# A change to a kernel

A Trainium2 kernel in raw Bass. Each change is traced through the code before it is run; then its result is given, and at the end why.

## The inputs

The reference program's inputs, by name, type and shape:

~~~text
x: float32 [4, 1024, 512]
ctx_1024: float32 [4, 1024, 512]
L0_xattn_Wq: float32 [512, 512]
L0_xattn_Wk: float32 [512, 512]
L0_xattn_Wv: float32 [512, 512]
L0_xattn_bv: float32 [512]
L0_xattn_Wo: float32 [512, 512]
L0_xattn_bo: float32 [512]
L0_ffn_controller: float32 [512, 32, 4]
L0_ffn_f1: float32 [512, 32, 4, 32]
L0_ffn_bias: float32 [32, 4, 32]
L0_ffn_f2: float32 [32, 4, 32, 512]
~~~

## The kernel

This version passes the check below. Parts that the changes do not touch are left out, as marked.

~~~python
from contextlib import ExitStack
import concourse.bass as bass
from concourse import mybir
F32 = mybir.dt.float32
F32R = mybir.dt.float32r
BF16 = mybir.dt.bfloat16
ALU = mybir.AluOpType
ACT = mybir.ActivationFunctionType
AX = mybir.AxisListType
P = 128
B, S, D = 4, 1024, 512
H, HD = 16, 32
HG = 4
NG = H // HG
T = B * S
CH = 512
NCH = T // CH
KD = D // P
TT = CH // P
E, ES = 32, 4
NE = E * ES
F = 32
GT = E
NGR = T // GT
E4 = NE // 4
EPS = 1e-5
# ... lines 27 to 30 left out
def scratch(nc):
    m = Plan()
    m.q_hi = nc.dram_tensor("q_hi", (NG, P, T), F32).ap()
    m.q_lo = nc.dram_tensor("q_lo", (NG, P, T), F32).ap()
    m.k_hi = nc.dram_tensor("k_hi", (NG, P, T), F32).ap()
    m.k_lo = nc.dram_tensor("k_lo", (NG, P, T), F32).ap()
    m.v = nc.dram_tensor("v_rows", (T, D), F32).ap()
# ... lines 38 to 43 stand in the diff
def project(nc, a, m):
    with ExitStack() as ctx:
        def sb(name, shape, dt):
            return ctx.enter_context(nc.sbuf_tensor(name, shape, dt))
        def sem(name):
            return ctx.enter_context(nc.semaphore(name))
        w_raw = sb("w_raw", [P, 3, KD, D], F32)
# ... lines 51 to 53 left out
        ident = sb("ident", [P, P], F32)
        x_in = sb("x_in", [P, TT, D], F32)
        xn = sb("xn", [P, TT, D], F32)
# ... lines 57 to 66 left out
        stats = sb("stats", [P, TT, 6], F32)
        mv = sb("mv", [P, TT, 2], F32)
        ve = sb("ve", [P, TT], F32)
        sd = sb("sd", [P, TT], F32)
        r0 = sb("r0", [P, TT], F32)
        r1 = sb("r1", [P, TT], F32)
        r2 = sb("r2", [P, TT], F32)
        rstd = sb("rstd", [P, TT], F32)
        gate = sb("gate", [P, 1], F32)
        bank = ctx.enter_context(nc.psum_tensor("p1_bank", [P, 8, 512], F32))
# ... lines 77 to 81 left out
        x_loaded = sem("x_loaded")
# ... lines 83 to 85 left out
        chain = sem("chain")
# ... lines 87 to 89 left out
        hi_done = sem("hi_done")
        lo_done = sem("lo_done")
# ... lines 92 to 101 left out
        CHAIN = 8
# ... lines 103 to 178 left out
                def link(c, n, ins):
                    ins.then_inc(chain, 1)
                    dve.wait_ge(chain, c * CHAIN + n)
# ... lines 182 to 295 left out
def attend(nc, a, m):
    NIT = B * NG
    ST = S // P
    SLOTS = 3
# ... lines 300 to 307 left out
    EARLY = len(CHUNKS)
# ... lines 309 to 317 left out
    INVERT = {2: 1, 7: 0}
    DIVIDE = {4: 1, 8: 0}
# ... lines 320 to 348 left out
    RINGS = {}
    with ExitStack() as ctx:
        def sb(name, shape, dt):
            return ctx.enter_context(nc.sbuf_tensor(name, shape, dt))
        def sem(name):
            return ctx.enter_context(nc.semaphore(name))
        ks = [sb(f"k_stack{i}", [P, HG, S], F32R) for i in range(SLOTS)]
# ... lines 356 to 361 left out
        ident = sb("ident2", [P, P], F32)
# ... lines 363 to 374 left out
        bank = ctx.enter_context(nc.psum_tensor("p2_bank", [P, 8, 512], F32))
        SR, MR = 3, 3
        SB, MX, OB, DB = 0, 3, 6, 7
        const_in = sem("const_in")
# ... lines 379 to 432 left out
        def load(eng, it):
            done = loaded[it % SLOTS]
            load_q(eng, it, 0, done)
            load_k(eng, it, slice(0, S), done)
            load_q(eng, it, 1, done)
            load_v(eng, it)
        with nc.Block() as block:
# ... lines 440 to 559 left out
                def take(it, half):
                    act.wait_ge(step_done, it * NS + (4 if half == 0 else NS))
                    if it > 0:
                        act.wait_ge(divided, it * 2 + half - 1)
                    act.copy(o_sb[:, half], bank[:, OB]).then_inc(o_read, 1)
                    act.copy(d_sb[:, half], bank[:, DB]).then_inc(o_read, 1)
# ... lines 566 to 586 left out
            def _(pe):
# ... lines 588 to 641 left out
                def sums(k):
                    c0, w = SPAN[k][0] - CH * STEPS[k][0], SPAN[k][1]
                    for h in range(HG):
                        mm = pe.matmul(bank[h * HD:(h + 1) * HD, DB, c0:c0 + w], ones[:],
                                       pt[:, k % 2, h, 0:w], start=(k in (0, 4)), stop=(k in (3, NS - 1)),
                                       tile_position=(0, h * HD), skip_group_check=True)
# ... lines 648 to 666 left out
                pe.wait_ge(row_ready, SLOTS)
                for h in range(HG):
                    score(0, 0, h)
                for it in range(NIT):
                    for k in range(NS):
# ... lines 672 to 706 stand in the diff
        ve = sb("ve3", [P, 1], F32)
        sd = sb("sd3", [P, 1], F32)
        r0 = sb("r03", [P, 1], F32)
        r1 = sb("r13", [P, 1], F32)
        rstd = sb("rstd3", [P, 1], F32)
# ... lines 712 to 728 stand in the diff
        attended = sem("attended")
        x2_done = sem("x2_done")
# ... lines 731 to 738 stand in the diff
        tie_done = sem("tie_done")
# ... lines 740 to 1039 stand in the diff
    NJG = E4 // JG
    NK = DC * NJG
    NT = T // P
    UT = 4
    NU = NT // UT
    GQ = P // GT
    RAW = 3
    RING = 3
    YR = 3
    XR = 4
    TB = 6
    with ExitStack() as ctx:
        def sb(name, shape, dt):
            return ctx.enter_context(nc.sbuf_tensor(name, shape, dt))
        def sem(name):
            return ctx.enter_context(nc.semaphore(name))
        in_hi = sb("in_hi", [P, E4, NGR], F32R)
        in_lo = sb("in_lo", [P, E4, NGR], F32R)
        raw = sb("f2_raw", [P, RAW, 4, JG, P], F32)
# ... lines 1059 to 1062 left out
        pick = sb("pick_in", [P, NT, P], F32)
        x2 = sb("x2_in", [P, XR, UT, P], F32)
        ident = sb("ident4", [P, P], F32)
        bank = ctx.enter_context(nc.psum_tensor("p4_bank", [P, 8, 512], F32))
        ident_in = sem("ident4_in")
        raw_in = [sem(f"f2_in{i}") for i in range(RAW)]
# ... lines 1069 to 1071 left out
        in_hi_done = sem("in_hi_done")
        in_lo_done = sem("in_lo_done")
# ... lines 1074 to 1078 left out
        turned = sem("y_turned")
        rows_a = sem("y_rows_a")
        rows_v = sem("y_rows_v")
        summed = sem("summed")
# ... lines 1083 to 1087 left out
        with nc.Block() as block:
            @block.sync
            def _(sp):
# ... lines 1091 to 1120 left out
                for i in range(XR):
                    sp.wait_ge(stored[i], 16 * (DC * NU // XR))
            @block.gpsimd
            def _(pool):
                for k in range(NK):
                    pool.wait_ge(w_hi_done, k + 1)
                    if k >= RING:
                        pool.wait_ge(made, k - RING + 1)
                    pool.tensor_tensor(w_lo[:, k % RING], raw[:, k // 4 % RAW, k % 4], w_hi[:, k % RING].bitcast(F32),
                                       ALU.subtract).then_inc(w_lo_done, 1)
# ... lines 1131 to 1137 stand in the diff
                        act.wait_ge(made, k - RING + 1)
                    act.copy(w_hi[:, k % RING], raw[:, k // 4 % RAW, k % 4]).then_inc(w_hi_done, 1)
                def keep(k):
                    act.wait_ge(made, k + 1)
                    for q in (0, 2):
                        es = q * E4 + k % NJG * JG
                        act.copy(y_t[:, :, es:es + JG],
                                 bank[:, k % 2 * 4 + q].rearrange("p (e g) -> p g e", e=JG)).then_inc(kept_a, 1)
                def rows(v):
                    for n in (0, 2):
                        t = v * UT + n
                        act.wait_ge(turned, t + 1)
                        if n == 0 and v >= YR:
                            act.wait_ge(summed, v - YR + 1)
                        act.copy(y[:, v % YR, n * GQ:(n + 1) * GQ].rearrange("p g d -> p (g d)"),
                                 bank[:, t % NT % TB]).then_inc(rows_a, 1)
                for k in range(RING):
                    values_hi(k)
                    weight_hi(k)
                for c in range(DC):
                    for g in range(NJG):
                        k = c * NJG + g
                        if c == 0 and g + RING < NJG:
                            values_hi(g + RING)
                        keep(k)
                        if k + RING < NK:
                            weight_hi(k + RING)
                    for u in range(NU):
                        rows(c * NU + u)
            @block.vector
# ... lines 1168 to 1176 stand in the diff
                        es = q * E4 + k % NJG * JG
                        dve.tensor_copy(y_t[:, :, es:es + JG],
                                        bank[:, k % 2 * 4 + q].rearrange("p (e g) -> p g e", e=JG)).then_inc(kept_v, 1)
                def rows(v):
                    for n in (1, 3):
                        t = v * UT + n
                        dve.wait_ge(turned, t + 1)
                        if n == 1 and v >= YR:
                            dve.wait_ge(summed, v - YR + 1)
                        dve.tensor_copy(y[:, v % YR, n * GQ:(n + 1) * GQ].rearrange("p g d -> p (g d)"),
                                        bank[:, t % NT % TB]).then_inc(rows_v, 1)
                def add(v):
                    dve.wait_ge(x_in[v % XR], 16 * (v // XR + 1))
                    dve.wait_ge(summed, v + 1)
# ... lines 1191 to 1206 left out
            def _(pe):
# ... lines 1208 to 1238 left out
                def combine(c, u):
# ... lines 1240 to 1246 left out
                    for n in range(UT):
                        for g in range(GQ):
                            mm = pe.matmul(bank[g * GT:(g + 1) * GT, TB + u % 2, n * P:(n + 1) * P],
                                           pick[:, u * UT + n, g * GT:(g + 1) * GT], y[:, v % YR, n * GQ + g],
                                           start=True, stop=True, tile_position=(0, g * GT))
                    mm.then_inc(summed, 1)
                for c in range(DC):
# ... lines 1254 to 1258 left out
                    pe.wait_ge(kept_v, (c + 1) * NJG * 2)
                    turn(c, 0)
                    turn(c, 1)
                    for u in range(NU):
# ... lines 1263 to 1277 stand in the diff
        return np.ascontiguousarray(np.asarray(x))
    i = inputs
    ctx = arr(i["ctx_1024"])
    r = np.arange(P)
    ban = np.where(r[:, None] >= r[None, :], np.float32(MASKED), np.float32(0))
    ban0 = ban.copy()
    ban0[0, 0] = 0.0
    out = {
# ... lines 1286 to 1291 left out
        "bv": arr(i["L0_xattn_bv"]),
        "bo": arr(i["L0_xattn_bo"]),
        "controller": arr(i["L0_ffn_controller"]).reshape(D, NE),
        "f1": arr(i["L0_ffn_f1"]).reshape(D, NE * F),
        "bias_col": arr(arr(i["L0_ffn_bias"]).reshape(4, E4, F).transpose(0, 2, 1)).reshape(P, E4),
        "f2": arr(arr(i["L0_ffn_f2"]).reshape(4, E4, F, KD, P).transpose(0, 2, 3, 1, 4)).reshape(P, KD, E4, P),
# ... lines 1298 to 1304 stand in the diff
    import numpy as np
    import concourse.bacc as bacc
    from concourse.bass_utils import run_bass_kernel_spmd
    nc = bacc.Bacc("TRN2", target_bir_lowering=False, num_devices=1)
# ... lines 1309 to 1316 left out
~~~

## The check

Each version is built for the chip and then run in the instruction-level simulator with its race detector on. The run must end, and the outputs must be finite and agree with the reference within bounds. A version can fail by a data race, a semaphore race, a deadlock, NaN or inf, wrong values, a read of memory that it has not written, or a refusal by the build. The simulator fills memory that was never written with NaN and refuses most reads of bytes that still belong to an earlier tile. The race detector takes semaphore waits and drains, with what follows from them, as order. Queue order serves between TensorE's matmuls and transposes, except in the row-tile case below; on another engine it does not order a compute instruction's write after an earlier compute instruction's read, whatever the distance. It also counts as data races, when nothing orders them, two engines on one PSUM bank and 32-partition quadrant, reads included; two matmuls from different row tiles of one tiling mode into one bank and quadrant; and two Pool instructions in which different Q7 cores both read or both write the same 16 partitions, the cores being counted from each operand's start partition. A wait on an engine's compute instruction covers its earlier compute instructions. Most reads of SBUF or PSUM bytes last written under another tensor's name are refused, padding included.

## Change 1, to the kernel above

~~~diff
--- before.py
+++ after.py
@@ -38,6 +38,7 @@
     m.o = nc.dram_tensor("o_t", (NG, P, T), F32).ap()
     m.pick = nc.dram_tensor("pick_rows", (T // P, NE, P), F32).ap()
     m.x2 = nc.dram_tensor("x_mid", (T, D), F32).ap()
+    m.xn = nc.dram_tensor("x_mid_norm", (T, D), F32).ap()
     return m
 def held(eng, value):
     return value if isinstance(value, int) else eng.snap(value)
@@ -672,35 +673,30 @@
                         full_width(it, k)
                         values(it, k)
                         sums(k)
-def dispatch(nc, a, m, inner):
-    NT = S // P
-    GB = S // GT
+def route(nc, a, m, pick_tok):
+    NT = T // P
     GQ = P // GT
     CHAIN = 7
+    XR = 3
+    MID, END = 2, 3
     with ExitStack() as ctx:
         def sb(name, shape, dt):
             return ctx.enter_context(nc.sbuf_tensor(name, shape, dt))
         def sem(name):
             return ctx.enter_context(nc.semaphore(name))
-        f1 = sb("f1_sb", [P, KD, NE * F], F32)
-        disp = sb("disp_t", [P, KD, NE, GB], F32)
-        wo_raw = disp[:, 0, 0:NE // 2].rearrange("p e g -> p (e g)").rearrange("p (k n) -> p k n", k=KD)
+        wo_raw = sb("wo_raw", [P, KD, D], F32)
         wo_hi = sb("wo_hi", [P, KD, D], F32R)
         wo_lo = sb("wo_lo", [P, KD, D], F32R)
         ctl = sb("ctl", [P, KD, NE], F32)
         bo_row = sb("bo_row", [P, D], F32)
-        bias = sb("bias_sb", [P, E4], F32)
         ident = sb("ident3", [P, P], F32)
         tie = sb("tie", [P, GT], F32)
-        blocks = sb("blocks3", [P, GQ], F32)
-        o_raw = sb("o_raw", [P, 2, KD, P], F32)
-        o_hi = sb("o_hi", [P, 2, KD, P], F32R)
-        o_lo = sb("o_lo", [P, 2, KD, P], F32R)
-        xb = sb("xb", [P, 2, D], F32)
-        x2 = sb("x2", [P, 2, D], F32)
-        xn = sb("xn3", [P, D], F32)
-        xn_hi = sb("xn_hi", [P, 2, D], F32R)
-        xn_lo = sb("xn_lo", [P, 2, D], F32R)
+        o_raw = sb("o_raw", [P, XR, KD, P], F32)
+        o_hi = sb("o_hi", [P, XR, KD, P], F32R)
+        o_lo = sb("o_lo", [P, XR, KD, P], F32R)
+        xb = sb("xb", [P, XR, D], F32)
+        x2 = sb("x2", [P, XR, D], F32)
+        xn = sb("xn3", [P, XR, D], F32)
         xn_t = sb("xn_t", [P, 2, KD, P], F32)
         stats = sb("stats3", [P, 6], F32)
         mv = sb("mv3", [P, 2], F32)
@@ -712,17 +708,16 @@
         gate = sb("gate3", [P, 1], F32)
         logits = sb("logits", [P, P], F32)
         best = sb("best", [P, GQ], F32)
-        pick_t = sb("pick_t", [P, 2, P], F32)
-        pick = sb("pick", [P, 2, GQ, NE], F32R)
+        pick_t = sb("pick_t", [P, XR, P], F32)
         bank = ctx.enter_context(nc.psum_tensor("p3_bank", [P, 8, 512], F32))
-        A, TB, LB, DB, EB, FB = 0, 2, 3, 4, 5, (7, 4)
+        A, TB, LB, DB = 0, 2, 4, 6
         const_in = sem("c3_in")
-        f1_in = sem("f1_in")
         wo_split = sem("wo_split")
-        o_loaded = [sem(f"o_loaded{i}") for i in range(2)]
-        x_loaded = [sem(f"x3_loaded{i}") for i in range(2)]
-        x2_stored = [sem(f"x2_stored{i}") for i in range(2)]
-        pick_stored = [sem(f"pick_stored{i}") for i in range(2)]
+        o_loaded = [sem(f"o_loaded{i}") for i in range(XR)]
+        x_loaded = [sem(f"x3_loaded{i}") for i in range(XR)]
+        x2_stored = [sem(f"x2_stored{i}") for i in range(XR)]
+        xn_stored = [sem(f"xn_stored{i}") for i in range(XR)]
+        pick_stored = [sem(f"pick_stored{i}") for i in range(XR)]
         o_hi_done = sem("o_hi_done")
         o_lo_done = sem("o_lo_done")
         xb_done = sem("xb_done")
@@ -731,8 +726,6 @@
         chain = sem("chain3")
         sd_done = sem("sd3_done")
         xn_done = sem("xn3_done")
-        xn_hi_done = sem("xn3_hi_done")
-        xn_lo_done = sem("xn3_lo_done")
         turned = sem("turned")
         xn_t_done = sem("xn_t_done")
         routed = sem("routed")
@@ -740,300 +733,302 @@
         best_done = sem("best_done")
         pick_t_done = sem("pick_t_done")
         pick_turned = sem("pick_turned")
-        pick_done = sem("pick_done")
+        pick_kept = sem("pick_kept")
+        o_src = m.o.rearrange("g p (i s) -> i p g s", s=P)
+        x_src = a.x.rearrange("b s d -> (b s) d").rearrange("(i p) d -> i p d", p=P)
+        x2_dst = m.x2.rearrange("(i p) d -> i p d", p=P)
+        xn_dst = m.xn.rearrange("(i p) d -> i p d", p=P)
+        with nc.Block() as block:
+            @block.sync
+            def _(sp):
+                sp.dma_start(wo_raw[:], a.wo_t.rearrange("(k p) n -> p k n", p=P)).then_inc(const_in, 16)
+                def load(i):
+                    if i >= XR:
+                        sp.wait_ge(o_lo_done, i - XR + 1)
+                    sp.dma_start(o_raw[:, i % XR], o_src[i]).then_inc(o_loaded[i % XR], 16)
+                    if i >= XR:
+                        sp.wait_ge(x2_done, i - XR + 1)
+                    sp.dma_start(xb[:, i % XR], x_src[i]).then_inc(x_loaded[i % XR], 16)
+                load(0)
+                for dst, src in ((bo_row[:], a.bo.unsqueeze(0).broadcast_to([P, D])),
+                                 (ident[:], a.ident), (ctl[:], a.controller.rearrange("(k p) n -> p k n", p=P)),
+                                 (tie[:], a.tie_row.unsqueeze(0).broadcast_to([P, GT]))):
+                    sp.dma_start(dst, src).then_inc(const_in, 16)
+                for i in range(1, NT):
+                    load(i)
+            @block.gpsimd
+            def _(pool):
+                pool.wait_ge(const_in, 16 * 5)
+                for i in range(NT):
+                    pool.wait_ge(o_hi_done, i + 1)
+                    if i >= XR:
+                        pool.wait_ge(attended, i - XR + 1)
+                    pool.tensor_tensor(o_lo[:, i % XR], o_raw[:, i % XR], o_hi[:, i % XR].bitcast(F32),
+                                       ALU.subtract).then_inc(o_lo_done, 1)
+                    pool.wait_ge(x_loaded[i % XR], (i // XR) * 16 + 16)
+                    pool.tensor_tensor(xb[:, i % XR], xb[:, i % XR], bo_row[:], ALU.add).then_inc(xb_done, 1)
+            @block.scalar
+            def _(act):
+                act.wait_ge(const_in, 16 * 5)
+                act.copy(wo_hi[:], wo_raw[:]).then_inc(wo_split, 1)
+                def o_part(i):
+                    act.wait_ge(o_loaded[i % XR], (i // XR) * 16 + 16)
+                    if i >= XR:
+                        act.wait_ge(attended, i - XR + 1)
+                    act.copy(o_hi[:, i % XR], o_raw[:, i % XR]).then_inc(o_hi_done, 1)
+                o_part(0)
+                o_part(1)
+                for s in range(NT + END):
+                    mid, end = s - MID, s - END
+                    if s + 2 < NT:
+                        o_part(s + 2)
+                    if 0 <= mid < NT:
+                        act.wait_ge(turned, mid + 1)
+                        if mid >= 2:
+                            act.wait_ge(routed, mid - 1)
+                        act.copy(xn_t[:, mid % 2], bank[:, TB + mid % 2]).then_inc(xn_t_done, 1)
+                    if s < NT:
+                        act.wait_ge(chain, s * CHAIN + 3)
+                        act.activation(sd[:], ve[:], ACT.Sqrt).then_inc(sd_done, 1)
+                        act.dma_start(x2_dst[s], x2[:, s % XR]).then_inc(x2_stored[s % XR], 16)
+                    if 0 <= end:
+                        act.wait_ge(pick_turned, end + 1)
+                        act.copy(pick_tok[:, end], bank[:, DB + end % 2, 0:NE]).then_inc(pick_kept, 1)
+                        act.dma_start(m.pick[end], pick_t[:, end % XR]).then_inc(pick_stored[end % XR], 16)
+                    if s < NT:
+                        act.wait_ge(xn_done, s + 1)
+                        act.dma_start(xn_dst[s], xn[:, s % XR]).then_inc(xn_stored[s % XR], 16)
+                for u in range(XR):
+                    n = len(range(u, NT, XR))
+                    act.wait_ge(x2_stored[u], 16 * n)
+                    act.wait_ge(xn_stored[u], 16 * n)
+                    act.wait_ge(pick_stored[u], 16 * n)
+            @block.vector
+            def _(dve):
+                dve.wait_ge(const_in, 16 * 5)
+                dve.wait_ge(wo_split, 1)
+                dve.tensor_tensor(wo_lo[:], wo_raw[:], wo_hi[:].bitcast(F32), ALU.subtract).then_inc(wo_split, 1)
+                def link(i, n, ins):
+                    ins.then_inc(chain, 1)
+                    dve.wait_ge(chain, i * CHAIN + n)
+                grouped = "p (g t) -> p g t"
+                def choose(i):
+                    dve.wait_ge(routed, i + 1)
+                    if i > 0:
+                        dve.wait_ge(pick_t_done, i)
+                    dve.tensor_tensor(logits[:].rearrange(grouped, g=GQ),
+                                      bank[:, LB + i % 2, 0:P].rearrange(grouped, g=GQ),
+                                      tie[:].unsqueeze(1).broadcast_to([P, GQ, GT]),
+                                      ALU.add).then_inc(tie_done, 1)
+                    dve.wait_ge(tie_done, i + 1)
+                    dve.tensor_reduce(best[:], logits[:].rearrange(grouped, g=GQ), AX.X,
+                                      ALU.max).then_inc(best_done, 1)
+                    if i >= XR:
+                        dve.wait_ge(pick_stored[i % XR], (i // XR) * 16)
+                        dve.wait_ge(pick_turned, i - XR + 1)
+                    dve.wait_ge(best_done, i + 1)
+                    dve.tensor_tensor(pick_t[:, i % XR].rearrange(grouped, g=GQ),
+                                      logits[:].rearrange(grouped, g=GQ),
+                                      best[:].unsqueeze(2).broadcast_to([P, GQ, GT]),
+                                      ALU.is_equal).then_inc(pick_t_done, 1)
+                def normalize(i):
+                    dve.wait_ge(attended, i + 1)
+                    dve.wait_ge(xb_done, i + 1)
+                    if i >= XR:
+                        dve.wait_ge(x2_stored[i % XR], (i // XR) * 16)
+                    dve.tensor_tensor(x2[:, i % XR], bank[:, A + i % 2], xb[:, i % XR],
+                                      ALU.add).then_inc(x2_done, 1)
+                    dve.wait_ge(x2_done, i + 1)
+                    link(i, 1, dve.bn_stats(stats[:], x2[:, i % XR]))
+                    dve.memset(gate[:], 0.0)
+                    link(i, 2, dve.bn_aggr(mv[:], stats[:]))
+                    dve.tensor_scalar(ve[:], mv[:, 1:2], EPS, None, ALU.add).then_inc(chain, 1)
+                def apply(i):
+                    dve.wait_ge(sd_done, i + 1)
+                    link(i, 4, dve.reciprocal(r0[:], sd[:]))
+                    link(i, 5, dve.scalar_tensor_tensor(r1[:], r0[:], r0[:, 0:1], ve[:], ALU.mult, ALU.mult))
+                    link(i, 6, dve.tensor_scalar(r1[:], r1[:], -0.5, 1.5, ALU.mult, ALU.add))
+                    link(i, 7, dve.tensor_tensor(rstd[:], r0[:], r1[:], ALU.mult))
+                    if i >= XR:
+                        dve.wait_ge(xn_stored[i % XR], (i // XR) * 16)
+                        dve.wait_ge(turned, i - XR + 1)
+                    dve.tensor_scalar(xn[:, i % XR], x2[:, i % XR], mv[:, 0:1], rstd[:], ALU.subtract,
+                                      ALU.mult).then_inc(xn_done, 1)
+                for s in range(NT + MID):
+                    if s < NT:
+                        normalize(s)
+                    if s >= MID:
+                        choose(s - MID)
+                    if s < NT:
+                        apply(s)
+            @block.tensor
+            def _(pe):
+                pe.wait_ge(wo_split, 2)
+                def project_out(i, ks):
+                    for k in ks:
+                        oh, ol = o_hi[:, i % XR, k], o_lo[:, i % XR, k]
+                        pe.matmul(bank[:, A + i % 2], oh, wo_hi[:, k], start=(k == 0), stop=False)
+                        pe.matmul(bank[:, A + i % 2], oh, wo_lo[:, k], start=False, stop=False)
+                        mm = pe.matmul(bank[:, A + i % 2], ol, wo_hi[:, k], start=False, stop=(k == KD - 1))
+                    return mm
+                for s in range(NT + END):
+                    mid, end = s - MID, s - END
+                    if s < NT:
+                        pe.wait_ge(o_lo_done, s + 1)
+                        if s >= 2:
+                            pe.wait_ge(x2_done, s - 1)
+                        project_out(s, range(0, KD // 2))
+                    if 0 <= mid < NT:
+                        pe.wait_ge(xn_done, mid + 1)
+                        if mid >= 2:
+                            pe.wait_ge(xn_t_done, mid - 1)
+                        for k in range(KD):
+                            mm = pe.transpose(bank[:, TB + mid % 2, k * P:(k + 1) * P], xn[:, mid % XR, k * P:(k + 1) * P],
+                                              ident[:])
+                        mm.then_inc(turned, 1)
+                    if s < NT:
+                        project_out(s, range(KD // 2, KD)).then_inc(attended, 1)
+                    if 0 <= end:
+                        pe.wait_ge(pick_t_done, end + 1)
+                        if end >= 2:
+                            pe.wait_ge(pick_kept, end - 1)
+                        pe.transpose(bank[:, DB + end % 2, 0:P], pick_t[:, end % XR], ident[:]).then_inc(pick_turned, 1)
+                    if 0 <= mid < NT:
+                        pe.wait_ge(xn_t_done, mid + 1)
+                        if mid >= 2:
+                            pe.wait_ge(tie_done, mid - 1)
+                        for k in range(KD):
+                            mm = pe.matmul(bank[:, LB + mid % 2, 0:P], ctl[:, k], xn_t[:, mid % 2, k],
+                                           start=(k == 0), stop=(k == KD - 1))
+                        mm.then_inc(routed, 1)
+def dispatch(nc, a, m, pick_tok, inner):
+    NT = T // P
+    GQ = P // GT
+    TS = 4
+    SETS = NT // TS
+    EQ = 4
+    NQ = E4 // EQ
+    with ExitStack() as ctx:
+        def sb(name, shape, dt):
+            return ctx.enter_context(nc.sbuf_tensor(name, shape, dt))
+        def sem(name):
+            return ctx.enter_context(nc.semaphore(name))
+        raw = sb("xn_raw", [P, 2, NT, P], F32)
+        x_hi = sb("xn_hi", [P, NT, P], F32R)
+        x_lo = sb("xn_lo", [P, NT, P], F32R)
+        f1 = sb("f1_sb", [P, 2, NE, F], F32)
+        disp = sb("disp_t", [P, NE, NGR], F32)
+        bias = sb("bias_sb", [P, E4], F32)
+        bank = ctx.enter_context(nc.psum_tensor("p3b_bank", [P, 8, 512], F32))
+        bias_in = sem("bias_in")
+        raw_in = [sem(f"xn_raw_in{i}") for i in range(2)]
+        f1_in = [sem(f"f1_in{i}") for i in range(2)]
+        hi_done = sem("xd_hi_done")
+        lo_done = sem("xd_lo_done")
         gathered = sem("gathered")
         taken_a = sem("taken_a")
         taken_v = sem("taken_v")
         hidden = sem("hidden")
-        biased = sem("biased")
-        relued = sem("relued")
-        o_src = m.o.rearrange("g p (i s) -> i p g s", s=P)
-        x_src = a.x.rearrange("b s d -> (b s) d").rearrange("(i p) d -> i p d", p=P)
-        x2_dst = m.x2.rearrange("(i p) d -> i p d", p=P)
+        summed = sem("inner_summed")
+        xn_src = m.xn.rearrange("(i p) (k d) -> k p i d", p=P, d=P)
+        f1_src = a.f1.rearrange("(k p) (e f) -> k p e f", p=P, f=F)
         with nc.Block() as block:
             @block.sync
             def _(sp):
-                for dst, src in ((wo_raw, a.wo_t.rearrange("(k p) n -> p k n", p=P)),
-                                 (ident[:], a.ident), (ctl[:], a.controller.rearrange("(k p) n -> p k n", p=P)),
-                                 (bo_row[:], a.bo.unsqueeze(0).broadcast_to([P, D])),
-                                 (tie[:], a.tie_row.unsqueeze(0).broadcast_to([P, GT])),
-                                 (blocks[:], a.block_cols), (bias[:], a.bias_col)):
-                    sp.dma_start(dst, src).then_inc(const_in, 16)
-                def load(i, n, first):
-                    tile, free = held(sp, i), held(sp, i - 1)
-                    if not (first and n < 2):
-                        sp.wait_ge(o_lo_done, free)
-                    sp.dma_start(o_raw[:, n % 2], o_src[tile]).then_inc(o_loaded[n % 2], 16)
-                    if not (first and n < 2):
-                        sp.wait_ge(x2_done, free)
-                    sp.dma_start(xb[:, n % 2], x_src[tile]).then_inc(x_loaded[n % 2], 16)
-                load(0, 0, True)
-                load(1, 1, True)
-                sp.dma_start(f1[:], a.f1.rearrange("(k p) n -> p k n", p=P)).then_inc(f1_in, 16)
-                for n in range(2, NT):
-                    load(n, n, True)
-                with sp.Fori(1, B) as b:
-                    for n in range(NT):
-                        load(b * NT + n, n, False)
-            def stages(b, n):
-                known = isinstance(b, int)
-                return (not (known and b == B), not (known and b == 0 and n < 1) and not (known and b == B and n > 0),
-                        not (known and b == 0 and n < 2))
+                def load(k):
+                    if k >= 2:
+                        sp.wait_ge(lo_done, (k - 1) * SETS)
+                    for h in range(2):
+                        sp.dma_start(raw[:, k % 2, h * NT // 2:(h + 1) * NT // 2], xn_src[k, :, h * NT // 2:(h + 1) * NT // 2]
+                                     ).then_inc(raw_in[k % 2], 16)
+                    if k >= 2:
+                        sp.wait_ge(hidden, (k - 1) * NQ)
+                    sp.dma_start(f1[:, k % 2], f1_src[k]).then_inc(f1_in[k % 2], 16)
+                load(0)
+                sp.dma_start(bias[:], a.bias_col).then_inc(bias_in, 16)
+                for k in range(1, KD):
+                    load(k)
             @block.gpsimd
             def _(pool):
-                pool.wait_ge(const_in, 16 * 7)
-                def o_part(b, n):
-                    pool.wait_ge(o_hi_done, b * NT + n + 1)
-                    pool.tensor_tensor(o_lo[:, n % 2], o_raw[:, n % 2], o_hi[:, n % 2].bitcast(F32),
-                                       ALU.subtract).then_inc(o_lo_done, 1)
-                def x_part(b, n):
-                    pool.wait_ge(x_loaded[n % 2], (b * (NT // 2) + n // 2) * 16 + 16)
-                    pool.tensor_tensor(xb[:, n % 2], xb[:, n % 2], bo_row[:], ALU.add).then_inc(xb_done, 1)
-                def body(b, first, last):
-                    for n in range(NT):
-                        i = b * NT + n
-                        if n < NT - 1 or not last:
-                            o_part(b + (n + 1) // NT, (n + 1) % NT)
-                            x_part(b + (n + 1) // NT, (n + 1) % NT)
-                        pool.wait_ge(xn_hi_done, i + 1)
-                        if not (first and n < 2):
-                            pool.wait_ge(gathered, (i - 1) * KD)
-                        pool.tensor_tensor(xn_lo[:, n % 2], xn[:], xn_hi[:, n % 2].bitcast(F32),
-                                           ALU.subtract).then_inc(xn_lo_done, 1)
-                o_part(0, 0)
-                x_part(0, 0)
-                body(0, True, False)
-                with pool.Fori(1, B - 1) as b:
-                    body(b, False, False)
-                body(B - 1, False, True)
+                for k in range(KD):
+                    for n in range(SETS):
+                        part = slice(n * TS, (n + 1) * TS)
+                        pool.wait_ge(hi_done, k * SETS + n + 1)
+                        if k > 0:
+                            pool.wait_ge(gathered, (k - 1) * SETS + n + 1)
+                        pool.tensor_tensor(x_lo[:, part], raw[:, k % 2, part], x_hi[:, part].bitcast(F32),
+                                           ALU.subtract).then_inc(lo_done, 1)
+            def rows(n):
+                return (disp[:, :, n * TS * GQ:(n + 1) * TS * GQ].rearrange("p e (t g) -> p e t g", g=GQ),
+                        bank[:, n % 2 * GQ:(n % 2 + 1) * GQ].rearrange("p g (t e) -> p e t g", t=TS))
             @block.scalar
             def _(act):
-                act.wait_ge(const_in, 16 * 7)
-                act.copy(wo_hi[:], wo_raw).then_inc(wo_split, 1)
-                def o_part(b, n, first):
-                    act.wait_ge(o_loaded[n % 2], (b * (NT // 2) + n // 2) * 16 + 16)
-                    if not (first and n < 2):
-                        act.wait_ge(attended, b * NT + n - 1)
-                    act.copy(o_hi[:, n % 2], o_raw[:, n % 2]).then_inc(o_hi_done, 1)
-                def take(b, n, k):
-                    act.wait_ge(gathered, (b * NT + n - 2) * KD + k + 1)
-                    if n == 2 and k == 0 and not (isinstance(b, int) and b == 0):
-                        act.wait_ge(hidden, b * 2)
-                    to = (n - 2) % NT
-                    act.copy(disp[:, k, :, to * GQ:(to + 1) * GQ].rearrange("p e g -> p g e"),
-                             bank[:, EB + k % 2].rearrange("p (g e) -> p g e", g=GQ)).then_inc(taken_a, 1)
-                def slot(b, n, first, last):
-                    i = b * NT + n
-                    head, middle, tail = stages(b, n)
-                    if head and not (last and n == NT - 1):
-                        o_part(b + (n + 1) // NT, (n + 1) % NT, first and n < 1)
-                    if middle:
-                        act.wait_ge(turned, i)
-                        if not (first and n < 3):
-                            act.wait_ge(routed, i - 2)
-                        act.copy(xn_t[:, (n - 1) % 2], bank[:, TB]).then_inc(xn_t_done, 1)
-                    if tail:
-                        take(b, n, 0)
-                    if head:
-                        act.wait_ge(chain, i * CHAIN + 3)
-                        act.activation(sd[:], ve[:], ACT.Sqrt).then_inc(sd_done, 1)
-                    if tail:
-                        take(b, n, 2)
-                        take(b, n, 3)
-                        act.dma_start(m.pick[i - 2], pick_t[:, n % 2]).then_inc(pick_stored[n % 2], 16)
-                    if head:
-                        act.dma_start(x2_dst[i], x2[:, n % 2]).then_inc(x2_stored[n % 2], 16)
-                        act.wait_ge(xn_done, i + 1)
-                        if not (first and n < 2):
-                            act.wait_ge(gathered, (i - 1) * KD)
-                        act.copy(xn_hi[:, n % 2], xn[:]).then_inc(xn_hi_done, 1)
-                o_part(0, 0, True)
-                for n in range(NT):
-                    slot(0, n, True, False)
-                with act.Fori(1, B - 1) as b:
-                    for n in range(NT):
-                        slot(b, n, False, False)
-                for n in range(NT):
-                    slot(B - 1, n, False, True)
-                for n in range(2):
-                    slot(B, n, False, True)
-                for u in range(2):
-                    act.wait_ge(x2_stored[u], 16 * B * NT // 2)
-                    act.wait_ge(pick_stored[u], 16 * B * NT // 2)
+                def high(k, n):
+                    part = slice(n * TS, (n + 1) * TS)
+                    act.wait_ge(raw_in[k % 2], (k // 2) * 32 + 32)
+                    if k > 0:
+                        act.wait_ge(gathered, (k - 1) * SETS + n + 1)
+                    act.copy(x_hi[:, part], raw[:, k % 2, part]).then_inc(hi_done, 1)
+                for n in range(SETS):
+                    high(0, n)
+                for k in range(KD):
+                    for n in range(0, SETS, 2):
+                        act.wait_ge(gathered, k * SETS + n + 1)
+                        if k > 0 and n == 0:
+                            act.wait_ge(hidden, k * NQ)
+                        act.copy(*rows(n)).then_inc(taken_a, 1)
+                        if k + 1 < KD:
+                            high(k + 1, n)
+                    if k + 1 < KD:
+                        for n in range(1, SETS, 2):
+                            high(k + 1, n)
             @block.vector
             def _(dve):
-                dve.wait_ge(const_in, 16 * 7)
-                dve.wait_ge(wo_split, 1)
-                dve.tensor_tensor(wo_lo[:], wo_raw, wo_hi[:].bitcast(F32), ALU.subtract).then_inc(wo_split, 1)
-                def link(i, n, ins):
-                    ins.then_inc(chain, 1)
-                    dve.wait_ge(chain, i * CHAIN + n)
-                grouped = "p (g t) -> p g t"
-                def choose(b, i, n, first):
-                    dve.wait_ge(routed, i - 1)
-                    if not (first and n == 2):
-                        dve.wait_ge(pick_t_done, i - 2)
-                    dve.tensor_tensor(logits[:].rearrange(grouped, g=GQ),
-                                      bank[:, LB, 0:P].rearrange(grouped, g=GQ),
-                                      tie[:].unsqueeze(1).broadcast_to([P, GQ, GT]),
-                                      ALU.add).then_inc(tie_done, 1)
-                    dve.wait_ge(tie_done, i - 1)
-                    dve.tensor_reduce(best[:], logits[:].rearrange(grouped, g=GQ), AX.X,
-                                      ALU.max).then_inc(best_done, 1)
-                    if not (first and n < 4):
-                        dve.wait_ge(pick_stored[n % 2], (b * (NT // 2) + (n - 2) // 2) * 16)
-                        dve.wait_ge(pick_turned, i - 3)
-                    dve.wait_ge(best_done, i - 1)
-                    dve.tensor_tensor(pick_t[:, n % 2].rearrange(grouped, g=GQ),
-                                      logits[:].rearrange(grouped, g=GQ),
-                                      best[:].unsqueeze(2).broadcast_to([P, GQ, GT]),
-                                      ALU.is_equal).then_inc(pick_t_done, 1)
-                    dve.wait_ge(pick_turned, i - 1)
-                    if not (first and n < 4):
-                        dve.wait_ge(gathered, (i - 3) * KD)
-                    dve.tensor_tensor(pick[:, n % 2],
-                                      bank[:, DB, 0:NE].unsqueeze(1).broadcast_to([P, GQ, NE]),
-                                      blocks[:].unsqueeze(2).broadcast_to([P, GQ, NE]),
-                                      ALU.mult).then_inc(pick_done, 1)
-                def slot(b, n, first):
-                    i = b * NT + n
-                    head, _, tail = stages(b, n)
-                    if tail:
-                        choose(b, i, n, first)
-                    if head:
-                        dve.wait_ge(attended, i + 1)
-                        dve.wait_ge(xb_done, i + 1)
-                        if not (first and n < 2):
-                            dve.wait_ge(x2_stored[n % 2], (b * (NT // 2) + n // 2) * 16)
-                        dve.tensor_tensor(x2[:, n % 2], bank[:, A + n % 2], xb[:, n % 2],
-                                          ALU.add).then_inc(x2_done, 1)
-                        dve.wait_ge(x2_done, i + 1)
-                        link(i, 1, dve.bn_stats(stats[:], x2[:, n % 2]))
-                        dve.memset(gate[:], 0.0)
-                        link(i, 2, dve.bn_aggr(mv[:], stats[:]))
-                        dve.tensor_scalar(ve[:], mv[:, 1:2], EPS, None, ALU.add).then_inc(chain, 1)
-                    if tail:
-                        dve.wait_ge(gathered, (i - 2) * KD + 2)
-                        to = (n - 2) % NT
-                        dve.tensor_copy(disp[:, 1, :, to * GQ:(to + 1) * GQ].rearrange("p e g -> p g e"),
-                                        bank[:, EB + 1].rearrange("p (g e) -> p g e", g=GQ)).then_inc(taken_v, 1)
-                    if head:
-                        dve.wait_ge(sd_done, i + 1)
-                        link(i, 4, dve.reciprocal(r0[:], sd[:]))
-                        link(i, 5, dve.scalar_tensor_tensor(r1[:], r0[:], r0[:, 0:1], ve[:], ALU.mult, ALU.mult))
-                        link(i, 6, dve.tensor_scalar(r1[:], r1[:], -0.5, 1.5, ALU.mult, ALU.add))
-                        link(i, 7, dve.tensor_tensor(rstd[:], r0[:], r1[:], ALU.mult))
-                        if not (first and n < 1):
-                            dve.wait_ge(xn_lo_done, i)
-                            dve.wait_ge(turned, i)
-                        dve.tensor_scalar(xn[:], x2[:, n % 2], mv[:, 0:1], rstd[:], ALU.subtract,
-                                          ALU.mult).then_inc(xn_done, 1)
-                    if n == 1 and not first:
-                        layer_one(b)
-                def layer_one(b):
-                    for half in range(2):
-                        es = slice(half * (E4 // 2), (half + 1) * (E4 // 2))
-                        dve.wait_ge(hidden, b * 2 + half - 1)
-                        to = inner[:, es, :].rearrange("p e (b g) -> p b e g", b=B)[:, b - 1]
-                        dve.tensor_tensor(to, bank[:, FB[half]].rearrange("p (e g) -> p e g", g=GB),
-                                          bias[:, es].unsqueeze(2).broadcast_to([P, E4 // 2, GB]),
-                                          ALU.add).then_inc(biased, 1)
-                        dve.wait_ge(biased, b * 2 + half - 1)
-                        dve.tensor_scalar(to, to, 0.0, None, ALU.max).then_inc(relued, 1)
-                for n in range(NT):
-                    slot(0, n, True)
-                with dve.Fori(1, B) as b:
-                    for n in range(NT):
-                        slot(b, n, False)
-                for n in range(2):
-                    slot(B, n, False)
+                dve.wait_ge(bias_in, 16)
+                for k in range(KD):
+                    for n in range(1, SETS, 2):
+                        dve.wait_ge(gathered, k * SETS + n + 1)
+                        if k > 0 and n == 1:
+                            dve.wait_ge(hidden, k * NQ)
+                        dve.tensor_copy(*rows(n)).then_inc(taken_v, 1)
+                    for n in range(NQ):
+                        part = inner[:, n * EQ:(n + 1) * EQ]
+                        got = bank[:, n].rearrange("p (e g) -> p e g", e=EQ)
+                        dve.wait_ge(hidden, k * NQ + n + 1)
+                        if k == 0:
+                            dve.tensor_tensor(part, got, bias[:, n * EQ:(n + 1) * EQ].unsqueeze(2).broadcast_to([P, EQ, NGR]),
+                                              ALU.add).then_inc(summed, 1)
+                        else:
+                            dve.wait_ge(summed, (k - 1) * NQ + n + 1)
+                            dve.tensor_tensor(part, got, part, ALU.add).then_inc(summed, 1)
             @block.tensor
             def _(pe):
-                pe.wait_ge(wo_split, 2)
-                def project_out(n, ks):
-                    for k in ks:
-                        oh, ol = o_hi[:, n % 2, k], o_lo[:, n % 2, k]
-                        pe.matmul(bank[:, A + n % 2], oh, wo_hi[:, k], start=(k == 0), stop=False)
-                        pe.matmul(bank[:, A + n % 2], oh, wo_lo[:, k], start=False, stop=False)
-                        mm = pe.matmul(bank[:, A + n % 2], ol, wo_hi[:, k], start=False, stop=(k == KD - 1))
-                    return mm
-                def gather(i, n, first, ks):
-                    for k in ks:
-                        oldest = first and n == 2
-                        if k == 0 and not oldest:
-                            pe.wait_ge(taken_a, (i - 2) * 3 - 1)
-                        if k == 1 and not oldest:
-                            pe.wait_ge(taken_a, (i - 2) * 3)
-                        if k == 2:
-                            pe.wait_ge(taken_a, (i - 2) * 3 + 1)
-                        if k == 3:
-                            pe.wait_ge(taken_v, i - 1)
-                        out = bank[:, EB + k % 2]
-                        rhs = pick[:, n % 2].rearrange("p g e -> p (g e)")
-                        pe.matmul(out, xn_hi[:, n % 2, k * P:(k + 1) * P], rhs, start=True, stop=False)
-                        pe.matmul(out, xn_lo[:, n % 2, k * P:(k + 1) * P], rhs, start=False,
-                                  stop=True).then_inc(gathered, 1)
-                def slot(b, n, first):
-                    i = b * NT + n
-                    head, middle, tail = stages(b, n)
-                    if head:
-                        pe.wait_ge(o_lo_done, i + 1)
-                        if not (first and n < 2):
-                            pe.wait_ge(x2_done, i - 1)
-                        project_out(n, range(0, KD // 2))
-                    if tail:
-                        pe.wait_ge(pick_t_done, i - 1)
-                        if n == 2 and not first:
-                            pe.wait_ge(biased, b * 2)
-                        if not (first and n == 2):
-                            pe.wait_ge(pick_done, i - 2)
-                        pe.transpose(bank[:, DB, 0:P], pick_t[:, n % 2], ident[:]).then_inc(pick_turned, 1)
-                    if head:
-                        project_out(n, range(KD // 2, KD)).then_inc(attended, 1)
-                    if middle:
-                        pe.wait_ge(xn_done, i)
-                        if not (first and n == 1):
-                            pe.wait_ge(xn_t_done, i - 1)
-                        for k in range(KD):
-                            mm = pe.transpose(bank[:, TB, k * P:(k + 1) * P], xn[:, k * P:(k + 1) * P], ident[:])
-                        mm.then_inc(turned, 1)
-                    if tail:
-                        pe.wait_ge(xn_lo_done, i - 1)
-                        pe.wait_ge(pick_done, i - 1)
-                        gather(i, n, first, (0, 1))
-                    if middle:
-                        pe.wait_ge(xn_t_done, i)
-                        if not (first and n == 1):
-                            pe.wait_ge(tie_done, i - 1)
-                        for k in range(KD):
-                            mm = pe.matmul(bank[:, LB, 0:P], ctl[:, k], xn_t[:, (n - 1) % 2, k],
-                                           start=(k == 0), stop=(k == KD - 1))
-                        mm.then_inc(routed, 1)
-                    if tail:
-                        gather(i, n, first, (2, 3))
-                    if n == 1 and not first:
-                        layer_one(b)
-                def layer_one(b):
-                    pe.wait_ge(f1_in, 16)
-                    pe.wait_ge(taken_a, b * NT * 3)
-                    pe.wait_ge(taken_v, b * NT)
-                    for half in range(2):
-                        for e in range(E4 // 2):
-                            for k in range(KD):
-                                for q in range(4):
-                                    es = q * E4 + half * (E4 // 2) + e
-                                    mm = pe.matmul(bank[q * F:(q + 1) * F, FB[half], e * GB:(e + 1) * GB],
-                                                   f1[:, k, es * F:(es + 1) * F], disp[:, k, es],
-                                                   start=(k == 0), stop=(k == KD - 1), tile_position=(0, q * F),
-                                                   skip_group_check=True)
+                for k in range(KD):
+                    for n in range(SETS):
+                        pe.wait_ge(lo_done, k * SETS + n + 1)
+                        if n >= 2:
+                            pe.wait_ge((taken_a, taken_v)[n % 2], k * SETS // 2 + n // 2)
+                        elif k > 0:
+                            pe.wait_ge(summed, (k - 1) * NQ + (n + 1) * GQ)
+                        for t in range(TS):
+                            i = n * TS + t
+                            for x in (x_hi, x_lo):
+                                for g in range(GQ):
+                                    part = slice(g * GT, (g + 1) * GT)
+                                    mm = pe.matmul(bank[:, n % 2 * GQ + g, t * NE:(t + 1) * NE], x[part, i], pick_tok[part, i],
+                                                   start=x is x_hi, stop=x is x_lo, tile_position=(g * GT, 0))
+                        mm.then_inc(gathered, 1)
+                    pe.wait_ge(f1_in[k % 2], (k // 2) * 16 + 16)
+                    pe.wait_ge(taken_a, (k + 1) * SETS // 2)
+                    pe.wait_ge(taken_v, (k + 1) * SETS // 2)
+                    for n in range(NQ):
+                        for e in range(EQ):
+                            for q in range(4):
+                                es = q * E4 + n * EQ + e
+                                mm = pe.matmul(bank[q * F:(q + 1) * F, n, e * NGR:(e + 1) * NGR],
+                                               f1[:, k % 2, es], disp[:, es], start=True, stop=True,
+                                               tile_position=(0, q * F), skip_group_check=True)
                         mm.then_inc(hidden, 1)
-                for n in range(NT):
-                    slot(0, n, True)
-                with pe.Fori(1, B) as b:
-                    for n in range(NT):
-                        slot(b, n, False)
-                for n in range(2):
-                    slot(B, n, False)
 def expand(nc, a, m, inner):
     DC = D // P
     JG = 4
@@ -1131,7 +1126,8 @@
             @block.scalar
             def _(act):
                 def values_hi(g):
-                    act.copy(in_hi[:, g * JG:(g + 1) * JG], inner[:, g * JG:(g + 1) * JG]).then_inc(in_hi_done, 1)
+                    act.activation(in_hi[:, g * JG:(g + 1) * JG], inner[:, g * JG:(g + 1) * JG],
+                                   ACT.Relu).then_inc(in_hi_done, 1)
                 def weight_hi(k):
                     act.wait_ge(raw_in[k // 4 % RAW], 16 * (k // 4 // RAW + 1))
                     if k >= RING:
@@ -1168,9 +1164,9 @@
             def _(dve):
                 def values_lo(g):
                     dve.wait_ge(in_hi_done, g + 1)
-                    dve.tensor_tensor(in_lo[:, g * JG:(g + 1) * JG], inner[:, g * JG:(g + 1) * JG],
-                                      in_hi[:, g * JG:(g + 1) * JG].bitcast(F32),
-                                      ALU.subtract).then_inc(in_lo_done, 1)
+                    dve.scalar_tensor_tensor(in_lo[:, g * JG:(g + 1) * JG], inner[:, g * JG:(g + 1) * JG], 0.0,
+                                             in_hi[:, g * JG:(g + 1) * JG].bitcast(F32), ALU.max,
+                                             ALU.subtract).then_inc(in_lo_done, 1)
                 def keep(k):
                     dve.wait_ge(made, k + 1)
                     for q in (1, 3):
@@ -1263,15 +1259,14 @@
                         combine(c, u)
                         if u + 2 < NU:
                             turn(c, u + 2)
-def build(nc, a, m, phases=(1, 2, 3, 4)):
-    if 1 in phases:
-        project(nc, a, m)
-    if 2 in phases:
-        attend(nc, a, m)
+def build(nc, a, m):
+    project(nc, a, m)
+    attend(nc, a, m)
     with nc.sbuf_tensor("inner", [P, E4, NGR], F32) as inner:
-        for n, phase in ((3, dispatch), (4, expand)):
-            if n in phases:
-                phase(nc, a, m, inner)
+        with nc.sbuf_tensor("pick_tok", [P, T // P, NE], F32R) as pick_tok:
+            route(nc, a, m, pick_tok)
+            dispatch(nc, a, m, pick_tok, inner)
+        expand(nc, a, m, inner)
 def layout(**inputs):
     import numpy as np
     def arr(x):
@@ -1298,7 +1293,6 @@
         "ident": np.eye(P, dtype=np.float32),
         "mask_st": arr(np.stack([ban.T, ban0.T])),
         "tie_row": np.linspace(0.0, 1e-6, GT, dtype=np.float32),
-        "block_cols": arr((r[:, None] // 32 == np.arange(4)[None, :]).astype(np.float32)),
     }
     return out
 def kernel(**inputs):
~~~

### Trace

**Step 1. The hunks in order.**
- `scratch`: new DRAM `m.xn` (T, D).
- `dispatch` is split. `route` has rings of XR=3, banks A 0-1, TB 2-3, LB 4-5, DB 6-7, new `xn_stored` and `pick_kept`, and output `pick_tok`. The Fori loops are unrolled over NT=32.
- New `dispatch`: `raw` (2 slots), `x_hi`, `x_lo`, `f1` (2 slots), `disp`, all eight banks, semaphores `raw_in`, `f1_in`, `hi_done`, `lo_done`, `gathered`, `taken_a/v`, `hidden`, `summed`.
- `expand`: ReLU moves into `values_hi` (activation) and `values_lo` (max, then subtract).
- `build`: `pick_tok` is scoped around `route` and `dispatch`. `block_cols` is dropped from the layout.

**Step 2. Space in dispatch.** `raw` is 32 KiB, `x_hi` 16, `x_lo` 16, `f1` 32, `disp` 64, `inner` 16, `pick_tok` 16. That is 192 KiB plus 128 bytes of bias, against about 208 KiB usable by the Trainium skill's SBUF page. It fits. `route` is far smaller.

**Step 3. Route, DVE.** Does `normalize(3)` overwrite `x2[:, 0]` while `apply(0)` reads it? `link(1, 1, ...)` waited on a later DVE instruction, which covers that read, and `x2_stored[0]` >= 16 covers the DMA. `mv` is rewritten by `bn_aggr(i+1)` only after `link(i+1, 1, ...)`. `xn[:, 0]` at i=3 waits for `xn_stored[0]` >= 16 and `turned` >= 1. `logits` at i waits for `pick_t_done` >= i. These are ordered.

**Step 4. Route, PE and PSUM.** At s=4, `project_out(4)` writes bank 0 after `x2_done` >= 3, so tile 2's read is over. The transpose for mid=2 writes bank 2 after `xn_t_done` >= 1. The scores for mid=2 write bank 4 after `tie_done` >= 1. The pick transpose for end=2 writes bank 6 after `pick_kept` >= 1. Each wait names the last reader of its bank.

**Step 5. Route, progress.** In slot s, ACT first copies `xn_t` for s-2, then does Sqrt(s), then takes `pick_turned` for s-3. DVE makes `pick_t` for s-3 in its slot s-1, so PE can supply it. At s=33 mid is 31; at s=34 end is 31. The final waits are n = 11, 11, 10 per slot, matching the stores. No cycle appears. `xn_stored` is drained, so `m.xn` is complete before the next block.

**Step 6. Dispatch, gather addressing.** SETS=8 and TS=4. Set n writes banks n%2*4+g from row tile g. Row tile g always takes bank g or 4+g, so two row tiles do not share a bank. The hi matmul has start=True and the lo matmul adds to the same columns; no other start hits that bank between them. `rows(n)` maps (t, g) to group columns n*16+t*4+g, which matches i*4+g.

**Step 7. Bank reuse in dispatch.** Gather n=2 at k=0 waits `taken_a` >= 1; n=3 waits `taken_v` >= 1. Layer one waits `taken_a` and `taken_v` >= 4(k+1). Gather k=1, n=0 waits `summed` >= 4 (banks 0-3) and n=1 waits >= 8. `disp` is rewritten after `hidden` >= 8k. These close.

**Step 8. The hi/lo handshake.** Which part does a given `hi_done` value stand for? The pool waits `pool.wait_ge(hi_done, k * SETS + n + 1)` with n running 0, 1, 2, ... 7. For k=0 ACT runs `for n in range(SETS): high(0, n)`, in the same order, so value n+1 means part n.

For k=1 ACT issues `high(k + 1, n)` inside `for n in range(0, SETS, 2)`, and only afterwards `for n in range(1, SETS, 2)`. The order is parts 0, 2, 4, 6, 1, 3, 5, 7, giving `hi_done` 9, 10, 11, 12, 13, 14, 15, 16.

Pool at k=1:
- n=0 waits 9: part 0 is written. Good.
- n=1 waits 10: parts 0 and 2 are written. Part 1 is not.
- n=2 waits 11: part 2 is covered.
- n=3 waits 12: parts 0, 2, 4, 6. Part 3 is not covered.
- n=5 waits 14: parts 1 and 3 have been added, part 5 has not.
- n=7 waits 16: covered.

**Step 9. Does another wait order part 1?** The pool's other wait at k=1, n=1 is `gathered` >= 2, a product of k=0. The ACT write `high(1, 1)` waits `raw_in[1]` >= 32 and `gathered` >= 2, and follows its copies for n=2, 4, 6 of k=0. None of these waits on the pool's k=1 subtraction, and nothing before the pool's read requires `high(1, 1)`. The pool's read of `x_hi[:, 4:8]` and ACT's write of the same bytes are thus unordered on every schedule. `lo_done` does not help: PE waits `lo_done` >= 10 and then reads `x_hi` part 1, also unordered against `high(1, 1)`. The same holds at k=2 and k=3.

**Step 10. Which symptom?** The old `x_hi` part 1 holds finite k=0 values, so no NaN arises. If the read came early, `x_lo` would be raw(k=1) minus hi(k=0), and values could be wrong too. The bytes were written under the same name, so it is not an uninitialised read. Progress: ACT's odd highs from k=1 on need their `raw` loads and the previous k's gathers, which PE finishes, so there is no deadlock.

**Step 11. Remaining places.** `raw` reuse waits `lo_done` >= 8 at k=2. By then `hi_done` >= 16 was needed for n=7 of k=1 only later, but all k=0 highs precede `lo_done` 8, so slot 0 is free. `f1` reuse waits `hidden` >= 8. `inner` in place waits for `summed` of the earlier k. In `expand`, `values_lo` forms max(x, 0) - hi, consistent with Relu in `values_hi`, and `inner` is complete from all four k passes.

**Step 12. Weighing.** The one certain fault is the pool's read of `x_hi` parts 1, 3 and 5 against ACT's writes from k=1 onward, because the count follows ACT's even-then-odd order while the pool reads in plain order. No earlier fault was seen in `route`. The forecast is a data race on `x_hi` in SBUF, with wrong values as the secondary consequence.

Verdict before the run: it fails with a data race (chance of passing: 3 in 100).

### Result

The version failed with a data race.

~~~text
RaceCondition: Single-core race (core 0)
WRITE(xn_hi) without proper synchronization with prior op READ(xn_hi) which is Pool instruction #690, but this WRITE is only synchronized with Pool instructions through #687.
Prior Instruction I-14584 :  PL TensorTensor wait:S[gathered]>=2 out=[dt.float32r@xn_lo_set+512:[[4096, 128], [1, 512]]] in=[dt.float32@xn_raw_set+4608:[[8192, 128], [1, 512]], dt.float32@xn_hi_set+512:[[4096, 128], [1, 512]]] op=AluOpType.subtract  update:S[xd_lo_done]++1
Current Instruction I-14691 : ACT TensorCopy wait:S[gathered]>=2 out=[dt.float32r@xn_hi_set+512:[[4096, 128], [1, 512]]] in=[dt.float32@xn_raw_set+4608:[[8192, 128], [1, 512]]]  update:S[xd_hi_done]++1
~~~

## Trying a fix

Steps 8 and 9 found it. Pool #690 is the k=1 subtraction of part 1 (offset 512, `gathered` >= 2), I-14691 is `high(1, 1)`; ACT's last `gathered` >= 7 reaches only #687, part 6 of k=0. Emitting highs in part order restores `hi_done`'s meaning for Pool.

~~~diff
--- before.py
+++ after.py
@@ -980,7 +980,5 @@
                         if k + 1 < KD:
                             high(k + 1, n)
-                    if k + 1 < KD:
-                        for n in range(1, SETS, 2):
-                            high(k + 1, n)
+                            high(k + 1, n + 1)
             @block.vector
             def _(dve):
~~~

ACT now writes parts 0 to 7 in order for every k, so `hi_done` >= k * SETS + n + 1 covers part n for Pool, and `lo_done` carries that order to PE. The total stays eight per k. The risk is a cycle: `high(k + 1, n + 1)` now precedes `rows(n + 2)`, but needs only gather n + 1, whose slot is freed by DVE's earlier copy. A fault hidden in later phases remains possible; a pass is likely. Chance of passing: 88 in 100.

The patched version passed the check.

The run confirms that plain part order removes the race, and the patch cures the fault; the patched version was not run on a chip. It gives up the even-first order: each odd high now stands before ACT's next `rows`. The forecast's "whose slot is freed by DVE's earlier copy" fails for n = 0: there gather 1 waits for `summed` when k > 0, and for no slot at k=0.

## Why change 1 failed

The deciding rule comes from the code: where each part's write itself raises the semaphore, as here, a wait for a count covers a part only if the write of that part is among those counted. The same order on both sides ensures this but is not required: at k=1 parts 2, 4, 6 and 7 are covered although the orders differ. Before the change, ACT raised `xn_hi_done` once per tile in tile order, and the pool waited for i + 1. The architecture page of the Trainium skill says that engines synchronise only through semaphores, so a chip could subtract the stale high part and give wrong values (not run).

The trace in hindsight. The forecast was right. Steps 8 and 9 decided it: the issue order set against the pool's waits, and the search for another wait.

Step 5 is false in "In slot s, ACT first copies `xn_t` for s-2". While s + 2 < NT, `o_part(s + 2)` is issued first; from s=1 on it waits for `attended` >= s, which PE's slot s-1 supplies, so there is still no cycle.

The failing run met the race that the trace forecast. It does not show the wrong values of step 10. The pass of the patched version also bears out step 12 in that no earlier fault was seen in `route`. No step that carried the finding rested on left-out lines.

To carry over. When a change moves some of a producer's parts to another place in its loop, list its increments in issue order beside the consumer's waits, and check for each count that the part then read is among those written.
